# A change to a kernel

A Trainium2 kernel in raw Bass. Each change is traced through the code before it is run; then its result is given, and at the end why.

## The inputs

From the reference program:

~~~python
kernel_name = 'mk_macaron_d1_jaxref_r4_fe6fb5'
~~~

The reference program's inputs, by name, type and shape:

~~~text
L0_attn_u: float32 [2, 1024, 512]
L0_attn_W_in: float32 [2320, 512]
L0_attn_conv_w: float32 [1280, 1, 4]
L0_attn_conv_b: float32 [1280]
L0_attn_dt_bias: float32 [16]
L0_attn_A_log: float32 [16]
L0_attn_D: float32 [16]
L0_attn_norm_w: float32 [1024]
L0_attn_W_out: float32 [512, 1024]
L0_ffn_W_router: float32 [512, 8]
L0_ffn_We_gate: float32 [8, 512, 352]
L0_ffn_We_up: float32 [8, 512, 352]
L0_ffn_We_down: float32 [8, 352, 512]
L0_ffn_Ws_gate: float32 [512, 704]
L0_ffn_Ws_up: float32 [512, 704]
L0_ffn_Ws_down: float32 [704, 512]
~~~

## The kernel

This version passes the check below. Parts that the changes do not touch are left out, as marked.

~~~python
import concourse.bass as bass
from concourse import mybir
P = 128
D = 512
KD = D // P
TOK = 2048
NT = TOK // P
NB = 4
TB = NT // NB
BATCH = 2
BPB = NB // BATCH
TPB = NT // BATCH
NE = 8
FE = 352
# ... lines 15 to 24 stand in the diff
RING = 3
OHN, OHB = 4, 3
# ... lines 27 to 45 stand in the diff
SH_W = [(128, 128, 128), (128, 128, 64)]
SH_AT = [[sum(sum(w) for w in SH_W[:s]) + sum(SH_W[s][:c]) for c in range(NF)] for s in range(NS)]
MIXED = (NS - 1, NF - 1)
SQUARES = KD * FE // P
assert SH_AT[-1][-1] + SH_W[-1][-1] == FS and 2 * SH_W[-1][-1] == P
def square(s, c, part, kc):
    col = 2 * (s * NF + c) + (0 if (s, c) == MIXED else part)
    at = col * KD + kc
# ... lines 54 to 56 left out
DI = HEADS * HD
# ... lines 58 to 60 left out
WU = 256
NWU = 9
# ... lines 63 to 73 left out
PLAN = ("ffn", "mixer", "ffn")
class Chain:
    def __init__(self, eng, sem):
        self.eng, self.sem, self.count = eng, sem, 0
    def mark(self, ins):
        ins.then_inc(self.sem, 1)
        self.count += 1
    def join(self):
        self.eng.wait_ge(self.sem, self.count)
    def step(self, ins):
        self.mark(ins)
        self.join()
def program(nc, x, w_router, w_gate, w_up, w_down, w_in, w_dt, conv, heads, norm_w, w_out, out):
# ... lines 87 to 89 left out
    F, R, B16, U32 = mybir.dt.float32, mybir.dt.float32r, mybir.dt.bfloat16, mybir.dt.uint32
    F16 = mybir.dt.float16
    ACT, ALU, AX = mybir.ActivationFunctionType, mybir.AluOpType, mybir.AxisListType
    def sb(name, shape, dt=F):
        return nc.alloc_sbuf_tensor(name, shape, dt)
    def sem(name):
        return nc.alloc_semaphore(name)
    def each(ap, n):
        return ap.rearrange("p (a o) -> p a o", o=1).broadcast_to([P, ap.shape[1], n])
    def some(ap, n):
        return ap.rearrange("p (o a) -> p o a", o=1).broadcast_to([P, n, ap.shape[1]])
    X = sb("X", [P, NT, D])
    ident = sb("ident", [P, P])
    iota = sb("iota", [P, P])
# ... lines 104 to 117 left out
    r_1 = sb("r_1", [P, NT])
    r_2 = sb("r_2", [P, NT])
    r_val = sb("r_val", [P, TOPK, NT])
    r_exp = sb("r_exp", [P, TOPK, NT])
    r_sum = sb("r_sum", [P, NT, NE], B16)
# ... lines 123 to 133 stand in the diff
    nw = sb("nw", [P, KI])
    negA = sb("negA", [P, HEADS])
    tri = sb("tri", [P, P])
# ... lines 137 to 140 left out
    def placer(start):
        at = [(start + 63) // 64 * 64]
        def place(name, shape, dt=F):
# ... lines 144 to 151 left out
    g_lo, u_lo, d_lo = [None] * RING, [None] * RING, [None] * RING
    g_lo[0] = ff("g_lo0", [P, KD, FE], R)
    u_lo[0] = ff("u_lo0", [P, KD, FE], R)
    d_lo[0] = ff("d_lo0", [P, NF, D], R)
    for m in range(1, RING):
        g_lo[m] = ff(f"g_lo{m}", [P, KD, FE], R)
        u_lo[m] = ff(f"u_lo{m}", [P, KD, FE], R)
    d_hi = [None, None]
    d_lo[1] = ff("d_lo1", [P, NF, D], R)
    d_hi[1] = ff("d_hi1", [P, NF, D], R)
    g_hi = ff("g_hi", [P, 2, KD, FE], R)
    u_hi = ff("u_hi", [P, 2, KD, FE], R)
    d_lo[2] = ff("d_lo2", [P, NF, D], R)
    d_hi[0] = ff("d_hi0", [P, NF, D], R)
    raw_at = [[nc.alloc_sbuf_tensor_at(f"{what}_raw{m}", t[m][:].shape, F, offset=t[m][:].tensor.manual_sbuf_range[0])
# ... lines 167 to 174 stand in the diff
    xs0 = ff("xs0", [P, 2, KD, D], R)
    xs1 = ff("xs1", [P, 2, KD, D], R)
    xs = [xs0, xs1]
    xn_at, xs0_at, xs1_at = (t[:].tensor.manual_sbuf_range[0] for t in (xn, xs0, xs1))
    r_a = ff("r_a", [P, NT, NE])
    r_b = ff("r_b", [P, NT, NE])
    r_top = ff("r_top", [P, NT, NE])
    r_idx = ff("r_idx", [P, NT, NE], U32)
    r_msk = ff("r_msk", [P, TOPK * NT, NE])
    r_cmp = ff("r_cmp", [P, NE, NT])
    spare = [(t[:].tensor.manual_sbuf_range[0], tiles) for t, tiles in ((g_lo[2], 5), (d_lo[2], 3))]
    assert u_lo[2][:].tensor.manual_sbuf_range[1] - spare[0][0] >= 5 * D * 4
    assert d_lo[2][:].tensor.manual_sbuf_range[1] - spare[1][0] >= 3 * D * 4
    tmpT = [nc.alloc_sbuf_tensor_at(f"tmpT{at}_{a}", [P, KD, P], F, offset=at + a * D * 4) for at, tiles in spare
# ... lines 189 to 197 stand in the diff
    oh_hi = nc.alloc_sbuf_tensor_at("oh_hi", [P, OHB, OHN, SLOTS], F16, offset=oh_lo[:].tensor.manual_sbuf_range[1])
    assert oh_hi[:].tensor.manual_sbuf_range[1] <= 229376
    XG = 6
    xg = nc.alloc_sbuf_tensor_at("xg", [P, XG, D], F, offset=xn_at)
    yg01 = nc.alloc_sbuf_tensor_at("yg01", [P, 2, TOPK, D], F, offset=xn_at + 8 * D * 2)
    yg23 = nc.alloc_sbuf_tensor_at("yg23", [P, 2, TOPK, D], F, offset=xn_at + 10 * D * 4)
# ... lines 204 to 209 stand in the diff
    wo = mx("wo", [P, 2, KI, D], R)
    xc = mx("xc", [P, NCH, D])
# ... lines 212 to 229 left out
    S = mx("S", [P, 2, DI])
# ... lines 231 to 246 left out
    mx_x = placer(xs1_at)
    w_hl = mx_x("w_hl", [P, 2, 2, KD, WU], R)
# ... lines 249 to 255 stand in the diff
    assert place_of(acc)[1] <= place_of(yg23)[0] and place_of(yg23)[1] <= place_of(wdt_raw)[0]
    assert place_of(wdt_raw)[0] >= xn_at + 3 * TB * D * 4 and place_of(cs_rows)[1] <= xs0_at
    assert place_of(g_lo[0])[1] <= place_of(zs)[0] + 2 * DI * 4 and place_of(u_lo[0])[1] <= place_of(zs)[0] + 3 * DI * 4
    assert place_of(w_hl) == place_of(xs1)
    bank = [nc.alloc_psum_tensor(f"bank{i}", [P, 512], F) for i in range(8)]
# ... lines 261 to 301 left out
    f_raw = [[sem(f"f_{what}raw{m}") for m in range(RING)] for what in "gud"]
    f_whi = [sem("f_ghi"), sem("f_uhi"), sem("f_dhi")]
    f_wlo = [sem("f_glo"), sem("f_ulo"), sem("f_dlo")]
# ... lines 305 to 312 left out
    t_tp = sem("t_tp")
    t_hi = sem("t_hi")
    t_lo = sem("t_lo")
    e_g = sem("e_g")
    e_u = sem("e_u")
    e_s = sem("e_s")
    e_h = sem("e_h")
    e_t = sem("e_t")
    e_hi = sem("e_hi")
    e_lo = sem("e_lo")
    t_dn = sem("t_dn")
# ... lines 324 to 379 left out
    m_yhi = sem("m_yhi")
    m_ylo = sem("m_ylo")
# ... lines 382 to 394 stand in the diff
    NEXT_ROWS = (2, 0)
    assert [t for at in sorted(ROUTED_AT) for t in range(*ROUTED_AT[at])] == list(range(NT))
# ... lines 397 to 405 left out
        nf, nm = phase_counts(k)
# ... lines 407 to 412 left out
        def after(s, n, each_turn, unit=1):
# ... lines 414 to 417 left out
    with block:
        @block.sync
        def _(sp):
            def load_x(b):
                sp.dma_start(X[:, b * TB:(b + 1) * TB, :], x[:, b * TB:(b + 1) * TB, :]).then_inc(s_x[b], 16)
            load_x(0)
            for dst, src in ((wr, w_router), (cw, conv), (hp, heads), (nw, norm_w)):
                sp.dma_start(dst[:], src).then_inc(s_const, 16)
            def ffn(k):
# ... lines 427 to 433 stand in the diff
                        sp.dma_start(to, w_up[ds].rearrange("o p c n -> p (o c) n")).then_inc(arrived, 16)
# ... lines 435 to 457 stand in the diff
                        sp.wait_ge(m_yg, 2 * (nm * NT - 2 + piece))
                    elif k:
                        wait_residual(sp, k)
# ... lines 461 to 468 left out
                for b in range(NB):
                    sp.wait_ge(n_xn, nf * NT + (2 * TB if nm and b == 0 else (b + 1) * TB))
                    sp.dma_start(token_x[b * TB * P:(b + 1) * TB * P, :].rearrange("(a p) n -> p a n", p=P),
                                 xn[:, b * TB:(b + 1) * TB]).then_inc(d_xn, 16)
                for t in range(2 * TB):
                    sp.wait_ge(n_cp, nf * 2 * TB + t + 1)
                    at = slice(t % TB * P, (t % TB + 1) * P)
# ... lines 476 to 484 stand in the diff
                sp.wait_ge(e_g, (nf + 1) * SLOTS)
                sp.wait_ge(e_u, (nf + 1) * SLOTS)
                sp.dma_start(x_raw[0][:], turned_x[1]).then_inc(b_in[1], 16)
            def mixer(k):
                nf, _ = phase_counts(k)
                sp.wait_ge(t_dn, nf * SLOTS)
                sp.wait_ge(t_tp, nf * SLOTS)
                sp.dma_start(zs[:], w_out.rearrange("a p k n -> p a (k n)")).then_inc(m_wo_raw, 16)
                for j in range(2):
                    sp.dma_start(w_raw[:, j], w_in[j]).then_inc(m_raw[j], 16)
                sp.dma_start(wdt_raw[:], w_dt).then_inc(m_wdt, 16)
                for w in range(2, NB * NWU):
                    sp.wait_ge(m_wlo, w - 1)
                    sp.dma_start(w_raw[:, w % 2], w_in[ORDER[w % NWU]]).then_inc(m_raw[w % 2], 16)
            for k, what in enumerate(PLAN):
                (ffn if what == "ffn" else mixer)(k)
            nf, _ = phase_counts(len(PLAN))
# ... lines 502 to 516 left out
        def _(pool):
# ... lines 518 to 534 left out
            pool.affine_select(out=tri[:], in_=tri[:], compare_op=ALU.is_ge, fill=0.0, base=0,
                               pattern=[[1, P]], channel_multiplier=-1).then_inc(s_ready, 1)
            pool.wait_ge(s_ready, READY)
# ... lines 538 to 544 stand in the diff
                n = tiles.stop - tiles.start
                own.step(pool.tensor_tensor(rstd[:, tiles], rstd[:, tiles], eps[:].broadcast_to([P, n]), ALU.add))
                pool.tensor_tensor(rstd[:, tiles], rstd[:, tiles], mhalf[:, 0:n], ALU.pow).then_inc(signal, 1)
# ... lines 548 to 551 left out
            def ffn(k):
                nf, nm = phase_counts(k)
                g0 = nf * SETS
                weights = lambda s: weights_of(g0, s)
# ... lines 556 to 561 left out
                def gather(n):
                    if n >= XG:
                        pool.wait_ge(t_tp, nf * SLOTS + n - XG + 1)
                    at = TILES[STEPS[n][0]][0] + STEPS[n][1]
# ... lines 566 to 569 left out
                pool.wait_ge(d_xn, (nf + 1) * NB * 16)
                pool.wait_ge(n_tp, (nf + 1) * NT - nm * TB)
# ... lines 572 to 580 stand in the diff
                pool.wait_ge(t_st[0], (nf + 1) * EVEN * 16 + ST0)
                pool.wait_ge(t_st[1], (nf + 1) * ODD * 16 + ST0)
                pool.wait_ge(t_tp, (nf + 1) * SLOTS)
                for t in range(NT):
# ... lines 585 to 590 left out
                    if t >= YG:
                        pool.wait_ge(g_add, (nf * NT + t - YG + 1) * TOPK)
# ... lines 593 to 595 left out
            def mixer(k):
                nf, _ = phase_counts(k)
# ... lines 598 to 686 left out
        def _(act):
# ... lines 688 to 690 left out
            act.activation(wr_hl[:, :, 0:NE], wr[:], ACT.Copy).then_inc(n_whi, 1)
# ... lines 692 to 699 stand in the diff
                    w = zs[:, c // 2, c % 2 * D:(c % 2 + 1) * D]
# ... lines 701 to 704 left out
            def ffn(k):
                nf, nm = phase_counts(k)
                g0, j0 = nf * SETS, nf * JOBS
                mixer_next = PLAN[k + 1:k + 2] == ("mixer",)
                weights = lambda piece, s: weights_of(nf, piece, s)
# ... lines 710 to 717 left out
                def chunk(job, c, par, width, before, between=()):
                    s = (job - j0) // 2 % NS
                    fw = SH_W[s][c]
# ... lines 721 to 723 left out
                    rows = slice(P - fw, P) if (s, c) == MIXED else slice(0, fw)
                    act.activation(gate[0:fw, par, 0:width], bank[par][rows, 0:width], ACT.Silu).then_inc(f_silu, 1)
# ... lines 726 to 728 left out
                    if c == 0 and before:
                        act.wait_ge(*before)
                    split_hi(hT[0:fw, 0, c, 0:width], gate[0:fw, par, 0:width], f_hhi)
                def x_hi(t):
                    act.wait_ge(b_in[t // TB - 2], (nf + 1) * 16)
                    at = slice(t % TB * P, (t % TB + 1) * P)
# ... lines 735 to 751 stand in the diff
                        act.wait_ge(t_st[q], (nf * (EVEN, ODD)[q] + j // 2) * 16 + ST0)
                    act.activation(ys[:, q, a], bank[Y + n % 2][:], ACT.Copy).then_inc(t_y, 1)
                    if a == count - 1:
                        act.wait_ge(t_y, s0 + n + 1)
                        act.dma_start(routed_y[first * P:(first + count) * P, :].rearrange("(a p) n -> p a n", p=P),
                                      ys[:, q, 0:count]).then_inc(t_st[q], 16)
# ... lines 758 to 765 left out
                for job in range(SJ):
# ... lines 767 to 777 left out
                    if job == 0:
                        act.wait_ge(n_sh, nf + 1)
                        act.activation(r_b[:], r_a[:], ACT.Exp).then_inc(n_ex, 1)
# ... lines 781 to 783 left out
                for n in range(SLOTS):
                    hidden(n)
                    if n:
# ... lines 787 to 796 stand in the diff
                for job in range(SJ):
# ... lines 798 to 815 left out
            def mixer(k):
# ... lines 817 to 823 left out
                def turn(i):
# ... lines 825 to 864 left out
                    def z_out(j, u, half):
                        after(m_zp, j * 8 + (u - 5) * 2 + half + 1, 8 * BPB)
                        place = 2 if (u, half) == (NWU - 1, 1) else 6 + half
# ... lines 868 to 955 left out
        def _(dve):
# ... lines 957 to 970 left out
            def lo_half(hl_lo, value, hl_hi, signal):
                dve.tensor_tensor(hl_lo, value, hl_hi.bitcast(F), ALU.subtract).then_inc(signal, 1)
            def block_stats(k, b, *amid):
                if k == 0:
                    dve.wait_ge(s_x[b], 16)
                tiles = range(b * TB, (b + 1) * TB)
# ... lines 977 to 983 left out
            def ffn(k):
                nf, nm = phase_counts(k)
                g0, j0 = nf * SETS, nf * JOBS
                wait_residual(dve, k)
                def x_lo_first(tiles):
                    for t in tiles:
                        b = t // TB
                        at = slice(t % TB * P, (t % TB + 1) * P)
# ... lines 992 to 1002 left out
                def choose():
# ... lines 1004 to 1019 left out
                    dve.tensor_tensor(r_sum[:], r_msk[:, 0:NT], r_msk[:, NT:2 * NT], ALU.add).then_inc(n_msk, 1)
                def place_rows():
                    rank = bank[1][:, 0:NT * NE].rearrange("p (t e) -> p t e", e=NE)
                    dve.wait_ge(n_rank, nf + 1)
                    own.mark(dve.tensor_copy(r_cnt[:], bank[1][:, NT * NE:NT * NE + NE]))
# ... lines 1025 to 1059 stand in the diff
                                                   r_b[:], ALU.mult))
                    own.join()
                    own.step(dve.tensor_reduce(r_pos[:], r_msk[:], AX.X, ALU.add))
                    dve.tensor_copy(slots[:], r_pos[:]).then_inc(n_slot, 1)
                    dve.wait_ge(n_slot, 2 * nf + 1)
                    own.mark(dve.tensor_scalar(r_hl_u[:, 0], slots[:], 7, None, ALU.logical_shift_right))
                    own.mark(dve.tensor_scalar(r_hl_u[:, 1], slots[:], P - 1, None, ALU.bitwise_and))
# ... lines 1067 to 1081 stand in the diff
                    buf = group % OHB
                    if group >= OHB:
# ... lines 1084 to 1093 left out
                def chunk(job, c, par, width, between=lambda: None):
                    s = (job - j0) // 2 % NS
                    fw = SH_W[s][c]
# ... lines 1097 to 1102 left out
                    dve.wait_ge(f_hhi, v + 1)
                    lo = hT[fw:P, 0, c, 0:width] if (s, c) == MIXED else hT[0:fw, 1, c, 0:width]
# ... lines 1105 to 1111 stand in the diff
                    dve.wait_ge(g_add, n_add[0])
                def add_shared(b):
# ... lines 1114 to 1120 left out
                def add_routed(t):
                    dve.wait_ge(g_y[t % YG], (nf * NT // YG + t // YG + 1) * TOPK * 16)
                    for slot in range(TOPK):
                        residual_written()
                        dve.scalar_tensor_tensor(X[:, t, :], yg[t % YG][:, slot], r_val[:, slot, t:t + 1], X[:, t, :],
                                                 ALU.mult, ALU.add).then_inc(g_add, 1)
                        n_add[0] += 1
                def x_lo(t):
                    b, at = (t // TB + 1) % 2, slice(t % TB * P, (t % TB + 1) * P)
                    dve.wait_ge(b_hi, nf * NT + t + 1 - nm * TB)
                    lo_half(xs[b][:, 1, :, at], x_raw[b][:, :, at], xs[b][:, 0, :, at], b_lo1)
                def first_lo(q):
                    dve.wait_ge(l_hi, q + 1)
                    lo_half(xb[:, 1, :, q * P:(q + 1) * P], bank[4 + q][:].rearrange("p (c t) -> p c t", c=KD),
# ... lines 1135 to 1141 stand in the diff
                    dve.wait_ge(e_u, s0 + n + 1)
# ... lines 1143 to 1149 stand in the diff
                    block_stats(k, 0)
# ... lines 1151 to 1202 left out
                for n in range(SLOTS):
                    if n:
# ... lines 1205 to 1217 stand in the diff
                    for c in range(NF):
                        chunk(j0 + SJ + job, c, (v + c) % 2, D)
# ... lines 1220 to 1226 left out
                        for q in range(2 * c, 2 * c + 2) if to_mixer and c < 2 else ():
# ... lines 1228 to 1230 left out
                            ln_scale(xn_m[:, q % 2], X[:, q, :], q).then_inc(l_xn, 1)
# ... lines 1232 to 1446 left out
        def _(pe):
# ... lines 1448 to 1466 left out
            def ffn(k):
# ... lines 1468 to 1522 left out
                def gate_up(job, c, par, s0, x_of, width, beside=None, amid=None):
# ... lines 1524 to 1526 left out
                    first = job == j0 and c == 0
# ... lines 1528 to 1532 left out
                    for part, dst in enumerate((bank[par], bank[2 + par])[:parts]):
# ... lines 1534 to 1537 left out
                        for n, (kc, hw, hx) in enumerate(terms):
# ... lines 1539 to 1542 left out
                            piece, later, at = square(s, c, part, kc)
# ... lines 1544 to 1552 left out
                def down(job, c, s, tiles, free, signal):
                    terms = [(0, 0), (0, 1)] if ((job - j0) // 2 % NS, c) == MIXED else HALVES
                    pe.wait_ge(f_hlo, job * NF + (c + 1) + LO0)
                    for a in tiles:
# ... lines 1557 to 1561 left out
                        if c == NF - 1:
                            ins.then_inc(signal, 1)
                n_acc, s0 = nf * 2 * SJ * TB, nf * SLOTS
# ... lines 1565 to 1567 left out
                def place(part):
                    for group in GROUPS_USED[part]:
                        if group == 0:
                            pe.wait_ge(f_acc, n_acc + PLACE_JOB * TB)
                        pe.wait_ge(n_oh, nf * GROUPS + group + 1)
                        for m in range(OHN):
# ... lines 1574 to 1587 stand in the diff
                def hidden_features(n):
                    pe.wait_ge(e_h, s0 + n + 1)
                    for c, (f0, fw) in enumerate(FCH):
                        ins = pe.transpose(bank[HT][0:fw, c * P:(c + 1) * P], gate[:, n % 2, f0:f0 + fw], ident[:])
                    ins.then_inc(e_t, 1)
# ... lines 1593 to 1606 stand in the diff
                transpose_x(range(nm * TB, TB))
                if k == 0:
# ... lines 1609 to 1891 left out
    def by_rows(w, rows=P):
# ... lines 1893 to 1907 left out
    units = np.concatenate([w_in[:, 2 * DI:2 * DI + 2 * P], w_in[:, DI:2 * DI], w_in[:, :DI]], axis=1)
    units = by_rows(units.reshape(D, NWU, WU).transpose(1, 0, 2))
# ... lines 1910 to 1928 left out
def kernel(**inputs):
# ... lines 1930 to 1934 left out
    for name, a in arrange(inputs).items():
        a = np.ascontiguousarray(a)
        arrays[f"in_{name}"] = a
        args.append(nc.dram_tensor(f"in_{name}", a.shape, mybir.dt.from_np(a.dtype), kind="ExternalInput").ap())
# ... lines 1939 to 1942 left out
~~~

## The check

Each version is built for the chip and then run in the instruction-level simulator with its race detector on. The run must end, and the outputs must be finite and agree with the reference within bounds. A version can fail by a data race, a semaphore race, a deadlock, NaN or inf, wrong values, a read of memory that it has not written, or a refusal by the build. The simulator fills memory that was never written with NaN and refuses most reads of bytes that still belong to an earlier tile. The race detector takes semaphore waits and drains, with what follows from them, as order. Queue order serves between TensorE's matmuls and transposes, except in the row-tile case below; on another engine it does not order a compute instruction's write after an earlier compute instruction's read, whatever the distance. It also counts as data races, when nothing orders them, two engines on one PSUM bank and 32-partition quadrant, reads included; two matmuls from different row tiles of one tiling mode into one bank and quadrant; and two Pool instructions in which different Q7 cores both read or both write the same 16 partitions, the cores being counted from each operand's start partition. A wait on an engine's compute instruction covers its earlier compute instructions. Most reads of SBUF or PSUM bytes last written under another tensor's name are refused, padding included.

## Change 1, to the kernel above

~~~diff
--- before.py
+++ after.py
@@ -15,10 +15,12 @@
 NS = 2
 NX = NE + NS
 TOPK = 2
-SLOTS = (TOPK * TOK + NE * (P - 1)) // P
-SMALL = NE - 1
-BIG = (SLOTS - SMALL) // 2
+HP = P // 2
+KINDS = "DSDSDDQDSDSDDQDSDSDSDQD"
+BIG, SMALL, MIX = (KINDS.count(kind) for kind in "DSQ")
+SLOTS = 2 * BIG + SMALL + MIX
 NTL = BIG + SMALL
+NALL = NTL + 2 * MIX
 SJ = NS * NB // 2
 JOBS = SJ + SJ
 SETS = NS + NTL + NS
@@ -27,19 +29,58 @@
 PLACE_JOB = 2
 AHEAD = 4
 GROUPS = TOPK * NT // OHN
-TILES = [(2 * BIG + t // 3, 1) if t % 3 == 2 else (2 * (t - t // 3), 2) for t in range(NTL)]
-STEPS = [(j, a) for j, (_, count) in enumerate(TILES) for a in range(count)]
-assert len(STEPS) == SLOTS and sorted(s + a for s, c in TILES for a in range(c)) == list(range(SLOTS))
-LAST = [n for n, (j, a) in enumerate(STEPS) if a == TILES[j][1] - 1]
-def pieces_at(n):
-    j, a = STEPS[n]
-    if j % 3 == 0:
-        found = [(2, j), (0, j + 1)] if a == 0 else [(1, j + 1), (2, j + 1)]
-    elif j % 3 == 1:
-        found = [(0, j + 1), (1, j + 1)] if a == 0 else [(0, j + 2), (2, j + 1)]
-    else:
-        found = [(1, j + 1)]
-    return [(piece, t) for piece, t in found if t]
+def tiles_of():
+    slot = {"D": 0, "S": 2 * BIG, "Q": 2 * BIG + SMALL}
+    place = {"D": 0, "S": BIG, "Q": NTL}
+    tiles, loads, expert_at = [], list(range(NS)), {}
+    for kind in KINDS:
+        sets = [NS + sum(at >= NS for at in loads)] if kind != "Q" else [min(loads + [0]) - 1 - h for h in range(2)]
+        tiles.append((slot[kind], 2 if kind == "D" else 1, sets))
+        expert_at.update((s, place[kind] + h) for h, s in enumerate(sets))
+        loads += sets
+        slot[kind] += tiles[-1][1]
+        place[kind] += len(sets)
+    return tiles, loads + [NS + NTL, NS + NTL + 1], expert_at
+TILES, LOADS, EXPERT_AT = tiles_of()
+STEPS = [(j, a) for j, (_, count, _) in enumerate(TILES) for a in range(count)]
+assert len(STEPS) == SLOTS and sorted(f + a for f, c, _ in TILES for a in range(c)) == list(range(SLOTS))
+MIXED_AT = [n for n, (j, _) in enumerate(STEPS) if len(TILES[j][2]) == 2]
+STEPS_OF = {s: [n for n, (j, _) in enumerate(STEPS) if s in TILES[j][2]] for _, _, sets in TILES for s in sets}
+STEPS_OF.update({NS + NTL: [SLOTS], NS + NTL + 1: [SLOTS + 2]})
+TURNED = TILES[STEPS[MIXED_AT[0] + 1][0]][2][0]
+def hi_place(s):
+    return (s + (s >= TURNED)) % 2
+def raw_place(s):
+    return LOADS.index(s) % RING
+def raw_times(s):
+    return LOADS.index(s) // RING + 1, len(range(raw_place(s), len(LOADS), RING))
+def raw_before(s):
+    return LOADS[LOADS.index(s) - RING] if LOADS.index(s) >= RING else None
+def whole(n):
+    return sum(at not in MIXED_AT for at in range(n))
+def schedule():
+    mid, late, low = ([[] for _ in range(SLOTS)] for _ in range(3))
+    for s in range(NS + 1, NS + NTL + 2):
+        at, alone = STEPS_OF[s][0], s == NS + NTL or len(STEPS_OF[s]) == 1
+        used = max((STEPS_OF[p][-1] for p in range(NS, s) if hi_place(p) == hi_place(s)), default=-3)
+        freed = STEPS_OF.get(raw_before(s), [-3])[-1]
+        mid[min(max(used, freed + 1, at - 2), SLOTS - 1)].append((0, s))
+        if s > NS + NTL:
+            break
+        ready = max(used, freed) + 1
+        mid[at - 2 if alone and ready <= at - 2 else max(ready, at - 1)].append((1, s))
+        ready = max(used + 2, freed + 3, at - 1)
+        if ready <= min(at, SLOTS - 1):
+            mid[ready].append((2, s))
+        else:
+            late[min(at, SLOTS - 1)].append((2, s))
+        low[at - 1 if at - 1 in MIXED_AT else STEPS_OF[s - 1][0]].append(s)
+    return [sorted(found, key=lambda item: (item[1], item[0])) for found in mid], late, low
+MID, LATER, LOW_AT = schedule()
+assert [s for found in LOW_AT for s in found] == list(range(NS + 1, NS + NTL + 1))
+for piece in range(3):
+    made = [s for n in range(SLOTS) for found in (MID, LATER) for p, s in found[n] if p == piece]
+    assert made == list(range(NS + 1, NS + NTL + (2 if piece == 0 else 1))), (piece, made)
 FCH = [(0, 128), (128, 128), (256, 96)]
 NF = len(FCH)
 FS = NS * FE
@@ -123,11 +164,11 @@
     r_cnt = sb("r_cnt", [P, NE])
     r_end = sb("r_end", [P, 2, 2, 4 + NE])
     r_til = sb("r_til", [P, 2, 4 + NE])
-    r_exp8 = sb("r_exp8", [P, 8, NE])
+    r_exp8 = sb("r_exp8", [P, 20, NE])
     r_pos = sb("r_pos", [P, TOPK * NT])
     slots = sb("slots", [P, TOPK * NT], U32)
-    r_te = sb("r_te", [P, SLOTS])
-    slot_e = sb("slot_e", [P, SLOTS], U32)
+    r_te = sb("r_te", [P, NALL])
+    slot_e = sb("slot_e", [P, NALL], U32)
     stri_b = sb("stri_b", [P, P], B16)
     cw = sb("cw", [P, NCH, TAPS + 1])
     hp = sb("hp", [P, 3 * HEADS])
@@ -167,8 +208,8 @@
                for m in range(RING)] for what, t in (("g", g_lo), ("u", u_lo), ("d", d_lo))]
     def half_of(piece, h, s):
         if h:
-            return (g_lo, u_lo, d_lo)[piece][s % RING][:]
-        return d_hi[s % 2][:] if piece == 2 else (g_hi, u_hi)[piece][:, s % 2]
+            return (g_lo, u_lo, d_lo)[piece][raw_place(s)][:]
+        return d_hi[hi_place(s)][:] if piece == 2 else (g_hi, u_hi)[piece][:, hi_place(s)]
     gate = ff("gate", [P, 2, D])
     hT = ff("hT", [P, 2, NF, D], R)
     xn = ff("xn", [P, NT, D])
@@ -189,9 +230,10 @@
             for a in range(tiles)]
     x_raw = [nc.alloc_sbuf_tensor_at(f"x_raw{b}", [P, KD, D], F, offset=at + KD * D * 4)
              for b, at in enumerate((xs0_at, xs1_at))]
-    r_in = nc.alloc_sbuf_tensor_at("r_in", [P, SLOTS, NE], F, offset=r_idx[:].tensor.manual_sbuf_range[0])
+    r_in = nc.alloc_sbuf_tensor_at("r_in", [P, NALL, NE], F, offset=r_idx[:].tensor.manual_sbuf_range[0])
+    r_far = nc.alloc_sbuf_tensor_at("r_far", [P, NT, NE], F, offset=r_idx[:].tensor.manual_sbuf_range[0])
     r_hl_u = nc.alloc_sbuf_tensor_at("r_hl_u", [P, 2, TOPK * NT], U32, offset=r_cmp[:].tensor.manual_sbuf_range[0])
-    r_out = nc.alloc_sbuf_tensor_at("r_out", [P, SLOTS, NE], F, offset=r_a[:].tensor.manual_sbuf_range[0])
+    r_out = nc.alloc_sbuf_tensor_at("r_out", [P, NALL, NE], F, offset=r_a[:].tensor.manual_sbuf_range[0])
     assert r_out[:].tensor.manual_sbuf_range[1] <= r_idx[:].tensor.manual_sbuf_range[0]
     assert r_in[:].tensor.manual_sbuf_range[1] <= r_cmp[:].tensor.manual_sbuf_range[0]
     oh_lo = nc.alloc_sbuf_tensor_at("oh_lo", [P, OHB, OHN, P], F16, offset=r_a[:].tensor.manual_sbuf_range[0])
@@ -204,6 +246,8 @@
     yg = [yg01[:, 0], yg01[:, 1], yg23[:, 0], yg23[:, 1]]
     ys = nc.alloc_sbuf_tensor_at("ys", [P, 2, 2, D], F, offset=xs0_at)
     xgT = nc.alloc_sbuf_tensor_at("xgT", [P, 2, 2, KD, P], R, offset=xs0_at + 8 * D * 2)
+    xg_f = nc.alloc_sbuf_tensor_at("xg_f", xgT[:].shape, F, offset=xgT[:].tensor.manual_sbuf_range[0])
+    h_f = nc.alloc_sbuf_tensor_at("h_f", hT[:].shape, F, offset=hT[:].tensor.manual_sbuf_range[0])
     mx = placer(arena)
     NQ = TB * HEADS
     zs = mx("zs", [P, TB, DI])
@@ -249,7 +293,7 @@
     pre = mx_x("pre", [P, 2, TAPS - 1 + D])
     place_of = lambda t: t[:].tensor.manual_sbuf_range
     assert place_of(zs)[1] <= place_of(d_lo[0])[1] and place_of(wo)[1] <= place_of(g_hi)[0]
-    assert (SETS - 1) % 2 == 0 and (SETS - 1) % RING == 2
+    assert hi_place(SETS - 1) == 0 and raw_place(SETS - 1) == 2 and raw_place(SETS - 2) == 1
     assert place_of(xc)[0] <= place_of(g_hi)[0] and place_of(u_hi)[0] + KD * FE * 4 <= place_of(xc)[1]
     assert place_of(w_raw)[0] == place_of(xg)[0] and place_of(w_raw)[1] <= place_of(yg01)[0]
     assert place_of(acc)[0] >= place_of(yg01)[1] and place_of(xgT)[1] <= xs1_at
@@ -382,13 +426,13 @@
     m_out = sem("m_out")
     m_res = sem("m_res")
     H0, LO0, ST0 = 2, 2, 1
-    EVEN, ODD = (NTL + 1) // 2, NTL // 2
+    EVEN, ODD = (len(TILES) + 1) // 2, len(TILES) // 2
     HT, XT, Y = 6, 7, 4
     PLACE = 7
     GROUPS_MADE = {0: (3, 4), 1: (5, 6), 2: (7,)}
     GROUPS_USED = [(0, 1, 2), (3,), (4,), (5,), (6,), (7,)]
     assert [g for part in GROUPS_USED for g in part] == list(range(GROUPS))
-    LATE = {n: 2 * TB + a for a, n in enumerate((27, 29, 32, 34))}
+    LATE = {n: 2 * TB + a for a, n in enumerate((24, 26, 29, 31))}
     SECOND = (0, 1, 1, 0)
     ROUTED_AT = {(1, 0): (0, 2), (1, 1): (2, 3), (1, 2): (3, 6), (2, 0): (6, 8), (2, 1): (8, 9), (2, 2): (9, 12),
                  (3, 0): (12, 14), (3, 1): (14, 15), (3, 2): (15, 16)}
@@ -427,7 +471,7 @@
                 nf, nm = phase_counts(k)
                 def load_piece(piece, e, s):
                     ds = bass.ds(e, 1)
-                    to, arrived = raw_at[piece][s % RING][:], f_raw[piece][s % RING]
+                    to, arrived = raw_at[piece][raw_place(s)][:], f_raw[piece][raw_place(s)]
                     if piece == 0:
                         sp.dma_start(to, w_gate[ds].rearrange("o p c n -> p (o c) n")).then_inc(arrived, 16)
                     elif piece == 1:
@@ -435,23 +479,22 @@
                     else:
                         sp.dma_start(to, w_down[ds].rearrange("o p c n -> p (o c) n")).then_inc(arrived, 16)
                 def used(piece, s):
-                    if s < NS:
+                    if 0 <= s < NS:
                         if piece < 2:
                             sp.wait_ge(f_gu, (nf * JOBS + (s + 1) * SJ // NS) * NF)
                         else:
                             sp.wait_ge(f_dn, (nf * 2 * SJ + (s + 1) * SJ // NS) * TB)
                     else:
-                        sp.wait_ge((e_g, e_u, t_dn)[piece], nf * SLOTS + LAST[s - NS] + 1)
+                        sp.wait_ge((e_g, e_u, t_dn)[piece], nf * SLOTS + STEPS_OF[s][-1] + 1)
                 def load(piece, s):
-                    if s >= RING:
-                        used(piece, s - RING)
-                    if s < NS:
+                    if raw_before(s) is not None:
+                        used(piece, raw_before(s))
+                    if 0 <= s < NS:
                         load_piece(piece, NE + s, s)
                     elif s >= NS + NTL:
                         load_piece(piece, NE + s - NS - NTL, s)
                     else:
-                        first, count = TILES[s - NS]
-                        at = first + count - 1
+                        at = EXPERT_AT[s]
                         load_piece(piece, sp.value_load(slot_e[0:1, at:at + 1], min_val=0, max_val=NE - 1), s)
                 for piece in range(3):
                     if k and piece < 2:
@@ -476,9 +519,9 @@
                     sp.dma_start(turned_x[t // TB, :, :, at], tmpT[t][:]).then_inc(b_out, 16)
                 sp.wait_ge(n_slot, 2 * (nf + 1))
                 sp.wait_ge(b_out, (nf + 1) * 2 * TB * 16)
-                for j in range(NTL + NS):
+                for j, s in enumerate(LOADS[NS:]):
                     for piece in range(3):
-                        load(piece, NS + j)
+                        load(piece, s)
                     if j == RING:
                         sp.wait_ge(f_gu, (nf * JOBS + SJ) * NF)
                         sp.dma_start(x_raw[1][:], turned_x[0]).then_inc(b_in[0], 16)
@@ -538,7 +581,7 @@
             def weights_of(g0, s, pieces=range(2)):
                 for piece in pieces:
                     pool.wait_ge(f_whi[piece], g0 + s + 1)
-                    pool.tensor_tensor(half_of(piece, 1, s), raw_at[piece][s % RING][:],
+                    pool.tensor_tensor(half_of(piece, 1, s), raw_at[piece][raw_place(s)][:],
                                        half_of(piece, 0, s).bitcast(F), ALU.subtract)\
                         .then_inc(f_wlo[piece], 1)
             def rsqrt_ln(tiles, signal):
@@ -572,9 +615,9 @@
                 for n in range(AHEAD):
                     gather(n)
                 weights(NS)
-                for n, (j, a) in enumerate(STEPS):
-                    if a == 0:
-                        weights(NS + j + 1)
+                for n in range(SLOTS):
+                    for s in LOW_AT[n]:
+                        weights(s)
                     if n + AHEAD < SLOTS:
                         gather(n + AHEAD)
                 weights_of(g0, NS + NTL + 1, (0,))
@@ -692,8 +735,9 @@
             def split_hi(dst, src, signal):
                 act.activation(dst, src, ACT.Copy).then_inc(signal, 1)
             def weights_of(nf, piece, s):
-                act.wait_ge(f_raw[piece][s % RING], (nf * SETS // RING + s // RING + 1) * 16)
-                split_hi(half_of(piece, 0, s), raw_at[piece][s % RING][:], f_whi[piece])
+                at, (times, each_ffn) = raw_place(s), raw_times(s)
+                act.wait_ge(f_raw[piece][at], (nf * each_ffn + times) * 16)
+                split_hi(half_of(piece, 0, s), raw_at[piece][at][:], f_whi[piece])
             def norm_w_out(chunks):
                 act.wait_ge(m_wo_raw, 16)
                 for c in chunks:
@@ -735,17 +779,21 @@
                     split_hi(xs[(t // TB + 1) % 2][:, 0, :, at], x_raw[(t // TB + 1) % 2][:, :, at], b_hi)
                 s0 = nf * SLOTS
                 def row_hi(n, bk):
+                    if n in MIXED_AT:
+                        return
                     act.wait_ge(t_tp, s0 + n + 1)
                     split_hi(xgT[:, n % 2, 0], bank[bk][:].rearrange("p (c t) -> p c t", c=KD), t_hi)
                 def hidden(n):
                     act.wait_ge(e_g, s0 + n + 1)
                     act.activation(gate[:, n % 2, 0:FE], bank[n % 2][:, 0:FE], ACT.Silu).then_inc(e_s, 1)
                 def hidden_hi(n):
+                    if n in MIXED_AT:
+                        return
                     act.wait_ge(e_t, s0 + n + 1)
                     split_hi(hT[:, 0, :, 0:P], bank[HT][:, 0:NF * P].rearrange("p (c t) -> p c t", c=NF), e_hi)
                 def result(n):
                     j, a = STEPS[n]
-                    first, count = TILES[j]
+                    first, count, _ = TILES[j]
                     q = j % 2
                     act.wait_ge(t_dn, s0 + n + 1)
                     if a == 0:
@@ -787,10 +835,12 @@
                         hidden_hi(n - 1)
                     if n + 1 < SLOTS:
                         row_hi(n + 1, XT)
-                    for piece, t in pieces_at(n):
-                        weights(piece, NS + t)
+                    for piece, s in MID[n]:
+                        weights(piece, s)
                     if n:
                         result(n - 1)
+                    for piece, s in LATER[n]:
+                        weights(piece, s)
                     if n in LATE:
                         x_hi(LATE[n])
                 hidden_hi(SLOTS - 1)
@@ -1025,35 +1075,72 @@
                     dve.tensor_copy(r_a[:], rank).then_inc(n_rcp, 1)
                     dve.wait_ge(n_rcp, nf + 1)
                     own.join()
-                    steps = r_cmp[:]
-                    own.step(dve.tensor_scalar(r_1[:], iota[:, 0:NT], float(P), None, ALU.mult))
-                    own.step(dve.tensor_tensor(steps, each(r_cnt[:], NT), some(r_1[:], NE), ALU.is_gt))
-                    own.mark(dve.tensor_reduce(r_til[:, 1, 4:], steps, AX.X, ALU.add))
-                    own.mark(dve.tensor_reduce(r_til[:, 0, 4:], steps.rearrange("p e (m o) -> p e m o", o=2)[:, :, :, 1],
-                                               AX.X, ALU.add))
+                    units, whole, rem, key, pos, extra, left, want, singles, limit, further, base, delta, delta2 = \
+                        (r_exp8[:, m] for m in range(14))
+                    units_u, whole_u = r_idx[:, 0], r_idx[:, 1]
+                    above = r_cmp[:, :, 0:NE]
+                    pairs, halves = r_til[:, 0, 4:], r_til[:, 1, 4:]
+                    own.mark(dve.tensor_scalar(units, r_cnt[:], float(HP - 1), None, ALU.add))
+                    own.mark(dve.tensor_scalar(whole, r_cnt[:], -1.0, 0.0, ALU.add, ALU.max))
                     own.join()
-                    pairs, odds = r_til[:, 0, 4:], r_til[:, 1, 4:]
-                    own.step(dve.scalar_tensor_tensor(odds, pairs, -2.0, odds, ALU.mult, ALU.add))
+                    own.mark(dve.tensor_copy(units_u, units))
+                    own.mark(dve.tensor_copy(whole_u, whole))
+                    own.join()
+                    own.mark(dve.tensor_scalar(units_u, units_u, 6, None, ALU.logical_shift_right))
+                    own.mark(dve.tensor_scalar(whole_u, whole_u, 8, None, ALU.logical_shift_right))
+                    own.join()
+                    own.mark(dve.tensor_copy(units, units_u))
+                    own.mark(dve.tensor_copy(whole, whole_u))
+                    own.join()
+                    own.mark(dve.tensor_reduce(r_1[:, 0:1], whole, AX.X, ALU.add))
+                    own.step(dve.scalar_tensor_tensor(rem, whole, -4.0, units, ALU.mult, ALU.add))
+                    own.step(dve.scalar_tensor_tensor(key, rem, float(NE), iota[:, 0:NE], ALU.mult, ALU.subtract))
+                    own.step(dve.tensor_tensor(above, some(key, NE), each(key, NE), ALU.is_gt))
+                    own.step(dve.tensor_reduce(pos, above, AX.X, ALU.add))
+                    own.step(dve.tensor_scalar(pos, pos, r_1[:, 0:1], -float(BIG), ALU.add, ALU.add))
+                    own.mark(dve.tensor_scalar(extra, pos, 0.0, None, ALU.is_lt))
+                    own.mark(dve.tensor_scalar(left, pos, 0.0, None, ALU.is_ge))
+                    own.mark(dve.tensor_scalar(want, rem, 4.0, 1.0, ALU.is_ge, ALU.add))
+                    own.join()
+                    own.mark(dve.tensor_tensor(pairs, whole, extra, ALU.add))
+                    own.mark(dve.scalar_tensor_tensor(rem, extra, -4.0, rem, ALU.mult, ALU.add))
+                    own.step(dve.tensor_tensor(want, want, left, ALU.mult))
+                    own.step(dve.tensor_tensor(above, above, some(want, NE), ALU.mult))
+                    own.step(dve.tensor_reduce(pos, above, AX.X, ALU.add))
+                    own.step(dve.tensor_scalar(singles, pos, -1.0, float(SMALL), ALU.mult, ALU.add))
+                    own.step(dve.scalar_tensor_tensor(singles, singles, 0.0, want, ALU.max, ALU.min))
+                    own.step(dve.scalar_tensor_tensor(rem, singles, -2.0, rem, ALU.mult, ALU.add))
+                    own.step(dve.tensor_scalar(halves, rem, 0.0, None, ALU.max))
                     own.step(dve.tensor_tensor(r_end[:, 0, :, 4:], r_til[:, :, 4:], r_til[:, :, 3:3 + NE], ALU.add))
                     own.step(dve.tensor_tensor(r_end[:, 1, :, 4:], r_end[:, 0, :, 4:], r_end[:, 0, :, 2:2 + NE], ALU.add))
                     own.step(dve.tensor_tensor(r_end[:, 0, :, 4:], r_end[:, 1, :, 4:], r_end[:, 1, :, 0:NE], ALU.add))
-                    before, upto, odd_before = r_end[:, 0, 0, 3:3 + NE], r_end[:, 0, 0, 4:], r_end[:, 0, 1, 3:3 + NE]
-                    base, limit, past, odd_at, delta, odd_slot, lower, upper = (r_exp8[:, m] for m in range(8))
+                    before, upto, halves_before = r_end[:, 0, 0, 3:3 + NE], r_end[:, 0, 0, 4:], r_end[:, 0, 1, 3:3 + NE]
+                    halves_upto = r_end[:, 0, 1, 4:]
+                    low, high = ([r_exp8[:, 14 + 2 * m + side] for m in range(3)] for side in range(2))
                     own.mark(dve.tensor_scalar(base, before, float(2 * P), None, ALU.mult))
                     own.mark(dve.tensor_scalar(limit, pairs, float(2 * P), None, ALU.mult))
-                    own.mark(dve.tensor_scalar(past, upto, float(2 * P), None, ALU.mult))
-                    own.mark(dve.tensor_scalar(odd_at, odd_before, -1.0, float(SLOTS - 1), ALU.mult, ALU.add))
-                    own.mark(dve.tensor_scalar(lower, before, 2.0, None, ALU.mult))
-                    own.mark(dve.tensor_scalar(upper, upto, 2.0, None, ALU.mult))
+                    own.mark(dve.tensor_scalar(low[0], before, 1.0, None, ALU.mult))
+                    own.mark(dve.tensor_scalar(high[0], upto, 1.0, None, ALU.mult))
+                    own.mark(dve.tensor_scalar(low[1], pos, float(BIG), None, ALU.add))
+                    own.mark(dve.tensor_scalar(low[2], halves_before, float(BIG + SMALL), None, ALU.add))
+                    own.mark(dve.tensor_scalar(high[2], halves_upto, float(BIG + SMALL), None, ALU.add))
+                    own.mark(dve.tensor_tensor(key, pos, singles, ALU.add))
+                    own.mark(dve.scalar_tensor_tensor(delta, upto, -2.0, pos, ALU.mult, ALU.add))
                     own.join()
-                    own.mark(dve.scalar_tensor_tensor(delta, odd_at, float(P), past, ALU.mult, ALU.subtract))
-                    own.mark(dve.scalar_tensor_tensor(odd_slot, odd_at, 1.0, odds, ALU.add, ALU.mult))
+                    own.mark(dve.tensor_tensor(high[1], low[1], singles, ALU.add))
+                    own.mark(dve.scalar_tensor_tensor(further, singles, float(P), limit, ALU.mult, ALU.add))
+                    own.mark(dve.tensor_scalar(delta, delta, float(2 * BIG), float(P), ALU.add, ALU.mult))
+                    own.mark(dve.scalar_tensor_tensor(delta2, key, -2.0, halves_before, ALU.mult, ALU.add))
+                    own.join()
+                    own.mark(dve.tensor_scalar(delta2, delta2, float(2 * SMALL), float(HP), ALU.add, ALU.mult))
                     own.mark(dve.tensor_tensor(r_top[:], r_a[:], some(limit, NT), ALU.is_ge))
+                    own.mark(dve.tensor_tensor(r_far[:], r_a[:], some(further, NT), ALU.is_ge))
                     own.mark(dve.tensor_tensor(r_b[:], r_a[:], some(base, NT), ALU.add))
                     own.join()
-                    own.mark(dve.tensor_scalar(odd_slot, odd_slot, 1.0, None, ALU.subtract))
                     own.mark(dve.tensor_tensor(r_top[:], r_top[:], some(delta, NT), ALU.mult))
+                    own.mark(dve.tensor_tensor(r_far[:], r_far[:], some(delta2, NT), ALU.mult))
                     own.join()
+                    own.step(dve.tensor_tensor(r_top[:], r_top[:], r_far[:], ALU.add))
                     own.step(dve.tensor_tensor(r_b[:], r_b[:], r_top[:], ALU.add))
                     for slot in range(TOPK):
                         own.mark(dve.tensor_tensor(r_msk[:, slot * NT:(slot + 1) * NT], r_msk[:, slot * NT:(slot + 1) * NT],
@@ -1067,15 +1154,14 @@
                     own.join()
                     own.step(dve.tensor_copy(r_hl[:], r_hl_u[:]))
                 def place_experts():
-                    odd_slot, lower, upper = (r_exp8[:, m] for m in range(5, 8))
+                    low, high = ([r_exp8[:, 14 + 2 * m + side] for m in range(3)] for side in range(2))
                     mine, other = r_in[:], r_out[:]
-                    own.mark(dve.tensor_tensor(mine, each(iota[:, 0:SLOTS], NE), some(lower, SLOTS), ALU.is_ge))
-                    own.mark(dve.tensor_tensor(other, each(iota[:, 0:SLOTS], NE), some(upper, SLOTS), ALU.is_ge))
-                    own.join()
-                    own.step(dve.tensor_tensor(mine, mine, other, ALU.subtract))
-                    own.step(dve.tensor_tensor(other, each(iota[:, 0:SLOTS], NE), some(odd_slot, SLOTS), ALU.is_equal))
-                    own.step(dve.tensor_tensor(mine, mine, other, ALU.add))
-                    own.step(dve.tensor_tensor(mine, mine, some(iota[:, 0:NE], SLOTS), ALU.mult))
+                    own.step(dve.tensor_tensor(mine, each(iota[:, 0:NALL], NE), some(low[0], NALL), ALU.is_ge))
+                    for bound, sign in ((high[0], ALU.subtract), (low[1], ALU.add), (high[1], ALU.subtract),
+                                        (low[2], ALU.add), (high[2], ALU.subtract)):
+                        own.step(dve.tensor_tensor(other, each(iota[:, 0:NALL], NE), some(bound, NALL), ALU.is_ge))
+                        own.step(dve.tensor_tensor(mine, mine, other, sign))
+                    own.step(dve.tensor_tensor(mine, mine, some(iota[:, 0:NE], NALL), ALU.mult))
                     own.step(dve.tensor_reduce(r_te[:], mine, AX.X, ALU.add))
                     dve.tensor_copy(slot_e[:], r_te[:]).then_inc(n_slot, 1)
                 def one_hots(group):
@@ -1105,7 +1191,7 @@
                     lo_half(lo, gate[0:fw, par, 0:width], hT[0:fw, 0, c, 0:width], f_hlo)
                 def down_lo(s):
                     dve.wait_ge(f_whi[2], g0 + s + 1)
-                    lo_half(half_of(2, 1, s), raw_at[2][s % RING][:], half_of(2, 0, s), f_wlo[2])
+                    lo_half(half_of(2, 1, s), raw_at[2][raw_place(s)][:], half_of(2, 0, s), f_wlo[2])
                 n_acc, n_add = [nf * 2 * SJ * TB], [nf * TOPK * NT]
                 def residual_written():
                     dve.wait_ge(f_acc, n_acc[0])
@@ -1135,7 +1221,11 @@
                             xb[:, 0, :, q * P:(q + 1) * P], l_lo)
                 s0 = nf * SLOTS
                 def row_lo(n, bk):
-                    dve.wait_ge(t_hi, s0 + n + 1)
+                    if n in MIXED_AT:
+                        dve.wait_ge(t_tp, s0 + n + 1)
+                        dve.tensor_copy(xg_f[:, n % 2, 0], bank[bk][:].rearrange("p (c t) -> p c t", c=KD))                            .then_inc(t_lo, 1)
+                        return
+                    dve.wait_ge(t_hi, nf * whole(SLOTS) + whole(n) + 1)
                     lo_half(xgT[:, n % 2, 1], bank[bk][:].rearrange("p (c t) -> p c t", c=KD), xgT[:, n % 2, 0], t_lo)
                 def hidden(n):
                     dve.wait_ge(e_s, s0 + n + 1)
@@ -1143,7 +1233,11 @@
                     h = gate[:, n % 2, 0:FE]
                     dve.tensor_tensor(h, h, bank[2 + n % 2][:, 0:FE], ALU.mult).then_inc(e_h, 1)
                 def hidden_lo(n):
-                    dve.wait_ge(e_hi, s0 + n + 1)
+                    if n in MIXED_AT:
+                        dve.wait_ge(e_t, s0 + n + 1)
+                        dve.tensor_copy(h_f[:, 0, :, 0:P], bank[HT][:, 0:NF * P].rearrange("p (c t) -> p c t", c=NF))                            .then_inc(e_lo, 1)
+                        return
+                    dve.wait_ge(e_hi, nf * whole(SLOTS) + whole(n) + 1)
                     lo_half(hT[:, 1, :, 0:P], bank[HT][:, 0:NF * P].rearrange("p (c t) -> p c t", c=NF),
                             hT[:, 0, :, 0:P], e_lo)
                 if not nm:
@@ -1205,13 +1299,17 @@
                         hidden_lo(n - 1)
                     if n + 1 < SLOTS:
                         row_lo(n + 1, XT)
+                    for piece, s in LATER[n - 1] if n else ():
+                        down_lo(s)
                     hidden(n)
-                    for piece, t in pieces_at(n):
+                    for piece, s in MID[n]:
                         if piece == 2:
-                            down_lo(NS + t)
+                            down_lo(s)
                     if n in LATE:
                         x_lo(LATE[n])
                 hidden_lo(SLOTS - 1)
+                for piece, s in LATER[SLOTS - 1]:
+                    down_lo(s)
                 for job in range(SJ):
                     v = (SJ + job) * NF + 1
                     to_mixer = job == SJ - 1 and PLAN[k + 1:k + 2] == ("mixer",)
@@ -1574,14 +1672,29 @@
                             ins = pe.matmul(bank[PLACE][:, 0:SLOTS], oh_lo[:, group % OHB, m], oh_hi[:, group % OHB, m],
                                             start=(group == 0 and m == 0), stop=(group == GROUPS - 1 and m == OHN - 1))
                         ins.then_inc(n_place if group == GROUPS - 1 else n_place_g, 1)
+                def arrived(piece, sets):
+                    for s in sets:
+                        times, each_ffn = raw_times(s)
+                        pe.wait_ge(f_raw[piece][raw_place(s)], (nf * each_ffn + times) * 16)
+                    return [raw_at[piece][raw_place(s)][:] for s in sets]
+                ROWS_OF = (slice(0, HP), slice(HP, P))
                 def project(n, dst, piece, signal):
                     j, a = STEPS[n]
+                    if n in MIXED_AT:
+                        raw = arrived(piece, TILES[j][2])
+                        for kc in range(KD):
+                            for w, rows in zip(raw, ROWS_OF):
+                                ins = pe.matmul(dst[rows, 0:FE], xg_f[:, n % 2, 0, kc, rows], w[:, kc],
+                                                start=(kc == 0), stop=(kc == KD - 1))
+                        ins.then_inc(signal, 1)
+                        return
+                    s = TILES[j][2][0]
                     if a == 0:
-                        pe.wait_ge(f_wlo[piece], g0 + NS + j + 1)
+                        pe.wait_ge(f_wlo[piece], g0 + s + 1)
                     m = 0
                     for kc in range(KD):
                         for hx, hw in HALVES:
-                            ins = pe.matmul(dst[:, 0:FE], xgT[:, n % 2, hx, kc], half_of(piece, hw, NS + j)[:, kc],
+                            ins = pe.matmul(dst[:, 0:FE], xgT[:, n % 2, hx, kc], half_of(piece, hw, s)[:, kc],
                                             start=(m == 0), stop=(m == 3 * KD - 1))
                             m += 1
                     ins.then_inc(signal, 1)
@@ -1593,14 +1706,23 @@
                 def routed_down(n):
                     j, a = STEPS[n]
                     pe.wait_ge(e_lo, s0 + n + 1)
-                    if a == 0:
-                        pe.wait_ge(f_wlo[2], g0 + NS + j + 1)
+                    s = TILES[j][2][0]
+                    if a == 0 and n not in MIXED_AT:
+                        pe.wait_ge(f_wlo[2], g0 + s + 1)
                     if n >= 2:
                         pe.wait_ge(t_y, s0 + n - 1)
+                    if n in MIXED_AT:
+                        raw = arrived(2, TILES[j][2])
+                        for c, (f0, fw) in enumerate(FCH):
+                            for w, rows in zip(raw, ROWS_OF):
+                                ins = pe.matmul(bank[Y + n % 2][rows], h_f[0:fw, 0, c, rows], w[0:fw, c],
+                                                start=(c == 0), stop=(c == NF - 1))
+                        ins.then_inc(t_dn, 1)
+                        return
                     m = 0
                     for c, (f0, fw) in enumerate(FCH):
                         for hh, hw in HALVES:
-                            ins = pe.matmul(bank[Y + n % 2][:], hT[0:fw, hh, c, 0:P], half_of(2, hw, NS + j)[0:fw, c],
+                            ins = pe.matmul(bank[Y + n % 2][:], hT[0:fw, hh, c, 0:P], half_of(2, hw, s)[0:fw, c],
                                             start=(m == 0), stop=(m == 3 * NF - 1))
                             m += 1
                     ins.then_inc(t_dn, 1)
~~~

### Trace

1. Hunks in order.
 - Constants and schedule: KINDS, TILES with a third field, LOADS, STEPS_OF, hi_place, raw_place, MID/LATER/LOW_AT.
 - Sizes: r_exp8 8→20 rows, r_te/slot_e to NALL.
 - half_of through the new places; aliases r_in, r_far, r_out, xg_f, h_f; one assert; EVEN/ODD; LATE.
 - sync: load_piece, used, load, the LOADS loop. Pool: weights_of and LOW_AT.
 - Act: weights_of, row_hi/hidden_hi skips, MID and LATER.
 - DVE: place_rows, place_experts, down_lo, row_lo, hidden_lo, LATER.
 - PE: arrived, project, routed_down.

2. Constants. KINDS has 23 letters: 13 D, 7 S, 3 Q. SLOTS=26+7+3=36, NTL=20, NALL=26, SETS=24. LOADS has 2+20+6+2=30 entries, so each raw place gets 10 loads per ffn, matching `len(range(raw_place(s), len(LOADS), RING))`. MIXED_AT=[10,21,33]. TURNED is the set of step 11, set 8. hi_place(23)=24%2=0; raw_place(23)=29%3=2; raw_place(22)=28%3=1. The changed assert holds.

3. Is `mid` safe for the hi buffers? Set 3 (step 2): gate and up at 0, down at 1. Set 4 (steps 3,4) replaces set 2, last used at step 1: gate at 1, up at 2, down at 3. Act at iteration n has waited `e_g` for step n, so up of n-1 is finished, and result(n-2) waited `t_dn` of step n-2. Gate needs used≤n, up used≤n-1, down used≤n-2: all met.

4. The turn: hi_place(7)=1 and hi_place(8)=1. Set 7 ends at step 9. Set 8: gate mid[10], up mid[10], down ready=max(11,12,10)=12>11, so late[11], after result(10). Set 9 gets 11, 11 and mid[13]. End: set 21 gets 33, 33, late[34]; set 22 gets 34, 34, late[35]; set 23's gate gets 35. DVE takes LATER[35] after its loop. Each use precedes its overwrite.

5. Raw ring: a wait met by wrong increments, or a blocked sync queue? Set 8 is load 10 and follows set 7 (load 7); sync waits e_g, e_u, t_dn of step 9. Set -1 is load 8, place 2, third time: PE waits 48, and 160+48 in the second ffn. Set 9 is load 11 and waits `e_g` of step 10. Set 10 is load 12, behind load(2,9), which waits t_dn of step 10; act needs it at 12, when result(10) has passed. No early increment can fill a count, since each reload follows the consumer's end.

6. Pool: LOW_AT puts set 8 at 10, set 9 at 11, set 7 at 6 and set 22 at 34. At n=6 Pool may block on mid[7], which needs rows up to 8; gather(9) was issued at n=5. The `f_wlo` counts stay g0+s+1 because mixed sets are never split and neither count includes them.

7. Does skipping act at mixed steps break counts? DVE waits `nf * whole(SLOTS) + whole(n) + 1`: whole(36)=33, whole(11)=10, so step 11 waits for 11, and ten t_hi precede it. e_hi is alike. No printed PE line waits on t_hi or e_hi; the PE step loop is left out.

8. xg_f write before old reads end? row_lo(10) runs in DVE iteration 9, after hidden(8) waited `e_u` of step 8, the last PE reader of buffer 0. Act's write of step 8 was consumed by that PE work. The name matches: DVE writes xg_f[:, n%2, 0] and PE reads the same. Act's write for step 12 follows the e_g of step 11, hence PE's use at step 10. Closed.

9. h_f: DVE writes h_f[:, 0, :, 0:P] after e_t of step n. The buffer is single and DVE's hidden_lo waits only `e_t` at a mixed step before it writes h_f, so down(n-1), which reads the buffer, must stand before the transposes of n. The Trainium skill's TensorE page says matmuls complete in program order; e_t covers the older read.

10. Mixed matmuls: fp32 stationary of 64 columns, moving 352 or 512 columns, output rows 0:64 and 64:128 of one bank. Two open groups with start in one bank: the Trainium skill's PSUM page limits clearing to the 32-partition quadrants written, so quadrants 0-1 and 2-3 stay apart. Both have the same row tile. Raw weights are DMA-written under the raw name and read as raw; the lo name does not touch them. In the third chunk only rows 0:96 are read.

11. place_rows arithmetic. units=(cnt+63)>>6, whole=max(cnt-1,0)>>8, rem=0..4. above[e,f]=key[f]>key[e] gives the rank. delta=(2·BIG+pos-2·upto)·128 starts singles at slot 26+pos. delta2=(2·SMALL+halves_before-2(pos+singles))·64 starts halves at slot 33. Expert places NTL+h agree with low[2]=20+halves_before. All consistent.

12. Capacity. Units total ≤71. With 12 whole pairs, 23 units remain: 4,4,3,3,3,3,2,1 uses one extra, 7 singles, 5 halves of 6. With 13 pairs, 4,3,3,3,2,2,1,1 gives 5 halves. With 10 pairs, three extras, then 4,4,4,4,3 leaves 5 halves. Only 14 or more whole pairs would overflow; for eight experts averaging 512 rows that is unlikely, yet the data is unseen.

13. DVE hazards and aliases. Every dependent group has join or step between. units_u and whole_u sit in r_idx, whose readers in choose precede the n_rank wait. r_far is 512 bytes, exactly r_idx, leaving r_msk intact until r_pos. r_in takes 832 bytes and reaches 320 into r_msk after r_pos is stepped; r_out's 832 is under 1536. low/high end at row 19 of 20. Local `whole` in place_rows does not hide the function for row_lo.

14. Late down_lo: at DVE iteration 12 it follows row_lo(13), which needs t_tp of step 13. PE must transpose 13 before down(11). Act's order, row_hi(n+1) before result(n-1), suits that, but the PE loop is left out.

15. Space: r_exp8 adds 384 bytes, r_te and slot_e give back 104, oh_hi 72. The total cannot be formed.

16. No fault found. The riskiest new access is DVE's write of xg_f before act's hidden of that step; `dve.wait_ge(e_u, s0 + n + 1)` in the prior hidden closes it. The remaining doubts are the unseen PE order, capacity and the SBUF end. A pass is expected.

Verdict before the run: it passes the check (chance of passing: 80 in 100).

### Result

The version passed the check.

## Why change 1 passed

A near version deadlocked:

~~~text
DeadlockException: Deadlock detected!
simulate(): machine quiescent with 18 timeline(s) still parked — deadlock:
  core 0 I-12431: parked on SemWait { wait: SyncWait { sync_type: semaphore, id: 143, ant_name: Some("b_lo1"), wait_mode: sem_ge_imm, wait_value: Some(4), wait_reg: None }, receive_overhead_ns: 12 }
  core 0 I-1367: parked on SemWait { wait: SyncWait { sync_type: semaphore, id: 182, ant_name: Some("t_dn"), wait_mode: sem_ge_imm, wait_value: Some(36), wait_reg: None }, receive_overhead_ns: 0 }
[cut]
~~~

From that version to this one:

~~~diff
--- before.py
+++ after.py
@@ -1306,9 +1306,9 @@
                         if piece == 2:
                             down_lo(s)
-                for piece, s in LATER[SLOTS - 1]:
-                    down_lo(s)
                     if n in LATE:
                         x_lo(LATE[n])
                 hidden_lo(SLOTS - 1)
+                for piece, s in LATER[SLOTS - 1]:
+                    down_lo(s)
                 for job in range(SJ):
                     v = (SJ + job) * NF + 1
~~~

DVE supplies the lo halves of tiles 8 to 11 for the later shared jobs from inside the routed step loop. `LATE` maps steps 24, 26, 29 and 31 to them, and `x_lo` ends in `lo_half(..., b_lo1)`, one increment each.

What keeps this right is the placement of `if n in LATE:` / `x_lo(LATE[n])` in the body of the loop over `n`, with the `LATER[SLOTS - 1]` loop after `hidden_lo(SLOTS - 1)`.

In the near version, `for piece, s in LATER[SLOTS - 1]:` stood before that `if`. By indentation the `if` became its body. The list holds one entry, `(2, 22)`, so the test ran once, with `n` left at 35, which is not a key of `LATE`. All four calls vanished. The message fits: a timeline is parked on `b_lo1` at 4, exactly the four increments lost.

The second line, `t_dn` at 36, is likely downstream: 36 is one past step 35, and PE likely stood at the `b_lo1` wait before issuing that step's down product. The message names no engine, and the PE loop is left out.

The rule comes from the code and the message: a wait needs its increments to be issued. The new schedule holds otherwise: set 8's down split falls in `LATER[11]`, after `result(10)`, and mixed steps drop out of `t_hi` and `e_hi` consistently through `whole(n)`.

On a chip. No chip run of this version is shown, and a pass in the simulator leaves that open.

The trace in hindsight. Steps 3 to 8, the schedule, the raw ring and the skipped counts, carried the forecast, and their numbers recount correctly.

The trace did not examine the `LATE` to `x_lo` to `b_lo1` chain that the near version broke; step 1 only lists `LATE`, and step 16 ranks `xg_f` as riskiest.

Step 12 samples demands needing 5 of 6 halves. With 12 whole pairs and remainders of seven 3s and one 2, all 6 are used, which still fits.

Steps 7, 9 and 14 rested partly on the left-out PE loop. The result settles that order, the SBUF end of step 15, and capacity for the inputs run; 14 or more whole pairs is not run.

To carry over. When a change inserts a Python loop next to an `if` inside an unrolled step loop, check by indentation which loop owns each following line, and count the increments against the waits, here four on `b_lo1`.
